# A change to a kernel

A Trainium2 kernel in raw Bass. Each change is traced through the code before it is run; then its result is given, and at the end why.

## The inputs

From the reference program:

~~~python
kernel_name = 'mk_sandwich_d1_jaxref_r4_c40fd2'
_drawn_inputs = setup_inputs
def setup_inputs(seed: int=0):
    np.random.seed(seed)
    _w = jnp.asarray
    def _L0_attn_setup():
        import jax, jax.numpy as jnp
        import numpy as np
        D, E, N, D_DELTA, D_CONV = (512, 1024, 16, 128, 4)
        B_SZ, L = (1, 512)
        EPS = 1e-05
        def _silu(x):
            return x * jax.nn.sigmoid(x)
        key = jax.random.key(seed)
        ks = jax.random.split(key, 16)
        s = lambda k, shape, scale: jax.random.normal(k, shape, dtype=jnp.float32) * scale
        return {'resid': s(ks[0], (B_SZ, L, D), 1.0), 'norm_w': jnp.ones((D,), jnp.float32), 'W_skip': s(ks[1], (D, E), D ** (-0.5)), 'W_in': s(ks[2], (D, E), D ** (-0.5)), 'conv_w': s(ks[3], (D_CONV, 1, E), D_CONV ** (-0.5)), 'conv_b': s(ks[4], (E,), 0.02), 'W_delta_1': s(ks[5], (E, D_DELTA), E ** (-0.5)), 'W_delta_2': s(ks[6], (D_DELTA, E), D_DELTA ** (-0.5)), 'b_delta_2': s(ks[7], (E,), 0.02), 'W_B': s(ks[8], (E, N), E ** (-0.5)), 'W_C': s(ks[9], (E, N), E ** (-0.5)), 'A_log': s(ks[10], (E, N), 0.5), 'W_D': jnp.ones((E,), jnp.float32), 'W_out': s(ks[11], (E, D), E ** (-0.5))}
    _L0_attn_in = _L0_attn_setup()
    def _L0_ffn_setup():
        import jax, jax.numpy as jnp
        import numpy as np
        TOP_K = 8
        key = jax.random.key(seed)
        k1, k2, k3 = jax.random.split(key, 3)
        B, S, H, E = (4, 1024, 512, 64)
        hidden_states = jax.random.normal(k1, (B, S, H), dtype=jnp.float32)
        router_weight = jax.random.normal(k2, (E, H), dtype=jnp.float32)
        router_bias = jnp.zeros((E,), dtype=jnp.float32)
        expert_bias = jax.random.normal(k3, (E, H), dtype=jnp.float32) * 0.1
        return {'hidden_states': hidden_states, 'router_weight': router_weight, 'router_bias': router_bias, 'expert_bias': expert_bias}
    _L0_ffn_in = _L0_ffn_setup()
    _d = {'L0_attn_resid': _L0_attn_in['resid'], 'L0_attn_norm_w': _L0_attn_in['norm_w'], 'L0_attn_W_skip': _L0_attn_in['W_skip'], 'L0_attn_W_in': _L0_attn_in['W_in'], 'L0_attn_conv_w': _L0_attn_in['conv_w'], 'L0_attn_conv_b': _L0_attn_in['conv_b'], 'L0_attn_W_delta_1': _L0_attn_in['W_delta_1'], 'L0_attn_W_delta_2': _L0_attn_in['W_delta_2'], 'L0_attn_b_delta_2': _L0_attn_in['b_delta_2'], 'L0_attn_W_B': _L0_attn_in['W_B'], 'L0_attn_W_C': _L0_attn_in['W_C'], 'L0_attn_A_log': _L0_attn_in['A_log'], 'L0_attn_W_D': _L0_attn_in['W_D'], 'L0_attn_W_out': _L0_attn_in['W_out'], 'L0_ffn_router_weight': _L0_ffn_in['router_weight'], 'L0_ffn_router_bias': _L0_ffn_in['router_bias'], 'L0_ffn_expert_bias': _L0_ffn_in['expert_bias']}
    _x0 = _d['L0_attn_resid']
    _d['L0_attn_resid'] = jax.random.normal(jax.random.fold_in(jax.random.key(seed), 1), (2, 2048, 512), dtype=_x0.dtype)
    del _x0
    return _d
def setup_inputs(seed=0):
    import zlib
    import numpy as np
    out = dict(_drawn_inputs(seed))
    spreads = {'L0_attn_norm_w': (1.0, 0.2), 'L0_attn_W_D': (1.0, 0.2), 'L0_ffn_router_bias': (0.0, 2.0)}
    factors = {'L0_attn_conv_b': 5.701, 'L0_attn_b_delta_2': 22.238}
    for name, (base, spread) in spreads.items():
        noise = np.random.default_rng([zlib.crc32(name.encode()), seed]).standard_normal(out[name].shape)
        drawn = base * np.exp(spread * noise) if base else spread * noise
        out[name] = jnp.asarray(drawn.astype(out[name].dtype))
    for name, factor in factors.items():
        out[name] = (out[name] * factor).astype(out[name].dtype)
    return out
~~~

## The kernel

This version passes the check below. Parts that the changes do not touch are left out, as marked.

~~~python
import concourse.bass as bass
from concourse import mybir
from contextlib import ExitStack
P = 128
D = 512
E = 1024
N = 16
DELTA = 128
TAPS = 4
EXPERTS = 64
TOP = 8
BATCH, LEN = 2, 2048
EPS = 1e-5
T = 256
CHUNKS = BATCH * LEN // T
PER_BATCH = LEN // T
TB = T // P
KD = D // P
ET = E // P
HALF = ET // 2
PAIRS = ET // 2
SLOTS = 32
SPAN = 2 * T
SB = SPAN // P
# ... lines 25 to 30 stand in the diff
        self.job, self.per, self.unit = job, per, unit
class Section:
    def __init__(self, jobs):
        self.jobs, self.seen = jobs, {}
    def value(self, signal, step, event):
# ... lines 36 to 40 left out
        before = sum(signal.job in jobs for jobs in self.jobs[:step])
        return (before * signal.per + event) * signal.unit
    def due(self, engine, signal, step, event):
        value = self.value(signal, step, event)
        key = id(engine), signal.sem.num
        if value <= self.seen.get(key, 0):
            return 0
        self.seen[key] = value
        return value
class Chain:
    def __init__(self, nc, stack, name):
        self.sem, self.count = stack.enter_context(nc.semaphore(name)), 0
    def link(self, engine, instruction):
        self.count += 1
# ... lines 55 to 61 stand in the diff
def turned_u(n):
    return n in TURNED_STATES
def before(states, s):
    return s // N * len(states) + sum(n < s % N for n in states)
def build(nc, resid, norm_w, w_skip, w_in, conv_w, conv_b, w_delta_1, w_delta_2, b_delta_2, w_b, w_c, a_log,
# ... lines 67 to 69 left out
    x_rows = resid.rearrange("b l d -> (b l) d")
    out_rows = out.rearrange("b l d -> (b l) d")
    tiles = lambda w: w.rearrange("(k p) n -> p k n", p=P)
    w_in_tiles, w_skip_tiles = tiles(w_in), tiles(w_skip)
    bc_dram = nc.dram_tensor("bc_dram", [2, 2 * N, SPAN], F32).ap()
# ... lines 75 to 80 stand in the diff
    due = sec.due
    with ExitStack() as stack:
        def sb(name, *shape):
            return stack.enter_context(nc.sbuf_tensor(name, list(shape), F32))
        win, wskip = sb("win", P, 2, KD, QE), sb("wskip", P, 2, KD, QE)
        wout = sb("wout", P, ET, D)
        wd1, wd2 = sb("wd1", P, ET, DELTA), sb("wd2", P, E)
        wbc = sb("wbc", P, ET, 2 * N)
        wrouter, ebias = sb("wrouter", P, KD, EXPERTS), sb("ebias", EXPERTS, D)
        neg_a = sb("neg_a", P, ET, N)
        taps, cbias = sb("taps", P, ET, TAPS), sb("cbias", P, ET)
        bdelta, dskip, nw = sb("bdelta", P, ET), sb("dskip", P, ET), sb("nw", P, KD)
        rbias, ones = sb("rbias", 1, EXPERTS), sb("ones", 1, P)
# ... lines 94 to 100 stand in the diff
        low = sb("low", P, T)
        delta, dx = sb("delta", P, ET, T), sb("dx", P, ET, T)
        bc_sb, b_t = sb("bc_sb", 2 * N, T), sb("b_t", P, 2, SB, N)
        delta_q, dx_q, xd_q = sb("delta_q", P, 2, 2, SPAN), sb("dx_q", P, 2, 2, SPAN), sb("xd_q", P, 2, SPAN)
        dx_t = sb("dx_t", P, 2, SB, QE)
        b_all, c_all = sb("b_all", P, 2, SPAN), sb("c_all", P, 2, 2, SPAN)
        operand = sb("operand", P, 3, 2, SPAN)
        u_t = sb("u_t", P, 2, SB, QE)
        h, hc = sb("h", P, 3, 2, SPAN), sb("hc", P, 3, 2, SPAN)
        carry = sb("carry", P, N, ET)
        y_out = sb("y_out", P, SB, QE)
        acc = sb("acc", P, 2, TB, QE)
        thg, gate = sb("thg", P, 2, 2, T), sb("gate", P, 2, 2, T)
        ys = sb("ys", P, ET, T)
        xp, z = sb("xp", P, TB, D), sb("z", P, TB, D)
        x1, h2 = sb("x1", P, TB, D), sb("h2", P, TB, D)
        o = gate[:].rearrange("p s e t -> p s (e t)")
        h2t = thg[:].rearrange("p s e (k t) -> p s (e k) t", t=P)
        rem, wt = sb("rem", P, TB, EXPERTS), sb("wt", EXPERTS, TB, P)
        top8 = sb("top8", P, TB, TOP)
        stat6 = sb("stat6", P, TB, 6)
        mvx, mvz, mvh, mvo = (sb(f"mv{n}", P, TB, 2) for n in "xzho")
        small = {n: sb(f"s_{n}", P, TB) for n in
                 ("varx", "ms", "r2", "varz", "rz", "nz", "varh", "rh", "nh", "nmx", "se", "rs", "ts", "varo", "ro", "no")}
        bank = stack.enter_context(nc.psum_tensor("bank", [P, 2, SPAN], F32))
        y_sum = stack.enter_context(nc.psum_tensor("y_sum", [P, SB, QE], F32))
        work = [stack.enter_context(nc.psum_tensor(f"work{n}", [P, 512], F32)) for n in range(4)]
        ex = work[3][:, TB * EXPERTS:2 * TB * EXPERTS].rearrange("p (b e) -> p b e", b=TB)
        signals = []
        def signal(name, job, per, unit=1):
            signals.append(Signal(nc, stack, name, job, per, unit))
            return signals[-1]
        def loads_of(name, job, per):
            return signal(name, job, per, 16)
        exp_ready, scan_done = signal("exp_ready", "scan", 2 * SLOTS), signal("scan_done", "scan", 2 * SLOTS)
        u_ready = signal("u_ready", "scan", before(PLAIN_STATES, SLOTS))
        ut_ready = signal("ut_ready", "scan", before(TURNED_STATES, SLOTS))
        ut_turned = signal("ut_turned", "scan", 2 * before(TURNED_STATES, SLOTS))
        carry_saved = signal("carry_saved", "scan", SLOTS)
        hc_ready, hc_read = signal("hc_ready", "scan", SLOTS), signal("hc_read", "scan", SLOTS)
        y_read = signal("y_read", "scan", 4)
        xd_turned = signal("xd_turned", "scan", 2)
        dxt_turned, dxt_ready = signal("dxt_turned", "scan", 4), signal("dxt_ready", "scan", 4)
        delta_loaded = [loads_of(f"delta_loaded{k}", "scan", 1) for k in range(2)]
        dx_loaded = [loads_of(f"dx_loaded{k}", "scan", 1) for k in range(2)]
# ... lines 146 to 158 stand in the diff
        th_ready, x_ready = signal("th_ready", "prep", PAIRS), signal("x_ready", "prep", PAIRS)
        low_done, low_ready = signal("low_done", "prep", 1), signal("low_ready", "prep", 1)
        bc_done, bc_ready = signal("bc_done", "prep", 1), signal("bc_ready", "prep", 1)
        bc_stored = loads_of("bc_stored", "prep", 1)
        bt_turned, bt_ready = signal("bt_turned", "prep", 1), signal("bt_ready", "prep", 1)
        z_done, z_read = signal("zd_done", "prep", PAIRS), signal("zd_read", "prep", PAIRS)
        exp_z, ln_ready = signal("exp_z", "prep", 2), signal("ln_ready", "prep", PAIRS)
        delta_ready, dx_ready = signal("delta_ready", "prep", PAIRS), signal("dx_ready", "prep", 2)
        delta_stored = [loads_of(f"delta_stored{k}", "prep", 1) for k in range(2)]
        dx_stored = [loads_of(f"dx_stored{k}", "prep", 1) for k in range(2)]
        xd_ready = signal("xd_ready", "prep", PAIRS)
        xd_stored = [loads_of(f"xd_stored{k}", "prep", 2) for k in range(2)]
        wskip_loaded = [loads_of(f"wskip_loaded{k}", "mix", 2) for k in range(2)]
        acc_loaded = [loads_of(f"acc_loaded{k}", "mix", 2) for k in range(2)]
        skip_done, thg_ready = signal("skip_done", "mix", PAIRS), signal("thg_ready", "mix", PAIRS)
        gate_ready = signal("gate_ready", "mix", PAIRS)
        y_turned, ys_ready = signal("y_turned", "mix", PAIRS), signal("ys_ready", "mix", PAIRS)
        xp_loaded, z0_ready = loads_of("xp_loaded", "mix", 1), signal("z0_ready", "mix", TB)
        out_done, z_ready = signal("out_done", "mix", TB), signal("z_ready", "mix", TB)
        var_z, nz_ready, x1_ready = (signal(n, "route", 1) for n in ("var_z", "nz_ready", "x1_ready"))
        var_h, nh_ready = signal("var_h", "route", 1), signal("nh_ready", "route", 1)
        zn_ready, h2_ready = signal("zn_ready", "route", TB), signal("h2_ready", "route", TB)
        h2_turned, h2t_ready = signal("h2_turned", "route", TB), signal("h2t_ready", "route", TB)
        logits_done, nmx_ready = signal("logits_done", "route", 1), signal("nmx_ready", "route", 1)
        e_ready, w_ready = signal("e_ready", "route", TB), signal("w_ready", "route", 1)
        w_turned, wt_ready = signal("w_turned", "route", 1), signal("wt_ready", "route", 1)
        eb_done, o_ready = signal("eb_done", "route", TB), signal("o_ready", "route", TB)
        var_o, no_ready = signal("var_o", "route", 1), signal("no_ready", "route", 1)
        on_ready, out_ready = signal("on_ready", "route", TB), signal("out_ready", "route", 1)
        out_stored = loads_of("out_stored", "route", 1)
        dve_chain, pool_chain = Chain(nc, stack, "dve_chain"), Chain(nc, stack, "pool_chain")
        loads, a_ready, ident_made, router_in, router_turned, vectors_ready, constants_made = (
            stack.enter_context(nc.semaphore(n)) for n in
# ... lines 192 to 195 left out
        vector_rows = h2[0:KD + (TAPS + 3) * ET, 0, 0:P]
# ... lines 197 to 205 left out
        with nc.Block() as block:
# ... lines 207 to 214 left out
            def _(pool):
                nc.gpsimd.memset(ident[:], 0.0).then_inc(ident_made, 1)
# ... lines 217 to 222 left out
            def _(act):
# ... lines 224 to 231 left out
                nc.scalar.activation(taps[:], turned[:, at:at + TAPS * ET].rearrange("p (k e) -> p e k", k=TAPS),
                                     ACT.Copy, scale=0.5).then_inc(vectors_ready, 1)
# ... lines 234 to 238 left out
            def _(pe):
# ... lines 240 to 244 left out
                nc.tensor.transpose(work[1][:, 0:vector_rows.shape[0]], vector_rows,
                                    ident[0:vector_rows.shape[0], 0:vector_rows.shape[0]]).then_inc(router_turned, 1)
# ... lines 247 to 251 left out
        def rows(chunk):
            return per_block(x_rows[chunk * T:(chunk + 1) * T, :])
# ... lines 254 to 262 left out
        with nc.Block() as block:
            @block.sync
            def _(sp):
# ... lines 266 to 327 left out
                def load_wskip(t, p):
                    if not (0 <= t < len(jobs) and "mix" in jobs[t]):
                        return
                    if v := due(sp, skip_done, t, p - 1):
                        sp.wait_ge(skip_done.sem, v)
# ... lines 333 to 345 left out
                def store_y(t, k):
# ... lines 347 to 351 left out
                    for p in (quarter % 2, ):
                        if v := due(sp, acc_loaded[p], 2 * stage - FIRST - 1, 2):
# ... lines 354 to 356 left out
                for t, jobs_now in enumerate(jobs):
                    i = FIRST + t
                    side, half = (i + 2) // 2 % 2, i % 2
                    part = slice(half * T, (half + 1) * T)
                    for s in range(SLOTS):
# ... lines 362 to 388 left out
                        if s in (1, 4):
                            load_wskip(t, s // 3 + 2)
                        if s in (7, 10):
                            load_wskip(t + 1, s // 3 - 2)
                        if "norm" in jobs_now and s == 13:
# ... lines 394 to 407 stand in the diff
                            sp.dma_start(xp[:], rows(i - 2)).then_inc(xp_loaded.sem, 16)
                        if "prep" in jobs_now:
                            for p in range(PAIRS):
                                if s == (17, 18, 26, 27)[p]:
                                    if v := due(sp, xd_ready, t, p + 1):
# ... lines 413 to 424 left out
                            for eh in range(2):
# ... lines 426 to 434 left out
                                if s == 28 + 2 * eh:
                                    if v := due(sp, dx_ready, t, eh + 1):
                                        sp.wait_ge(dx_ready.sem, v)
                                    for loaded in dx_loaded:
                                        if v := due(sp, loaded, t - 1 - half, 1):
# ... lines 440 to 445 stand in the diff
                        if "route" in jobs_now and s == 30:
                            if v := due(sp, out_ready, t, 1):
                                sp.wait_ge(out_ready.sem, v)
                            sp.dma_start(per_block(out_rows[(i - 3) * T:(i - 2) * T, :]), o).then_inc(
                                out_stored.sem, 16)
# ... lines 451 to 456 left out
            def _(pool):
# ... lines 458 to 467 left out
                def make_u(t, s):
                    if not (now := slot_of(t, s)):
                        return
                    t, s = now
# ... lines 472 to 484 left out
                def weigh(t, s):
                    if not (now := slot_of(t, s)):
                        return
                    t, s = now
# ... lines 489 to 496 left out
                                            c_all[:, j % 2, s % 2:s % 2 + 1].to_broadcast([P, 2, SPAN]),
                                            ALU.mult).then_inc(hc_ready.sem, 1)
                for t, jobs_now in enumerate(jobs):
                    for s in range(SLOTS):
# ... lines 501 to 512 stand in the diff
                                link(times(small["ms"][:], small["ms"][:], now[:, 2]))
                                link(rstd(small["r2"][:], small["ms"][:], small["ms"][:]))
                            if s == 18:
                                link(times(now[:, 0], now[:, 2], small["r2"][:]))
                                minus_mean_times(now[:, 3], mvx, now[:, 2])
                                minus_mean_times(now[:, 1], mvx, now[:, 0]).then_inc(s_ready.sem, 1)
                        if "prep" in jobs_now:
# ... lines 520 to 526 left out
                        if "route" in jobs_now:
# ... lines 528 to 532 left out
                            if s == 4:
# ... lines 534 to 539 left out
                                nc.gpsimd.tensor_tensor(x1[:], xp[:], z[:], ALU.add).then_inc(x1_ready.sem, 1)
# ... lines 541 to 563 left out
            def _(act):
                def scaled(to, of, scale, bias):
                    return nc.scalar.activation(to, of, ACT.Identity, bias=bias, scale=scale)
                def decay(t, s, q):
# ... lines 568 to 582 left out
                    nc.scalar.activation(to, delta_q[:, k, q], ACT.Exp,
                                         scale=neg_a[:, et, n:n + 1]).then_inc(exp_ready.sem, 1)
                def make_ut(t, s, pair):
                    if not (now := slot_of(t, s)):
                        return
                    t, s = now
# ... lines 589 to 598 left out
                    for b in (2 * pair, 2 * pair + 1):
                        last = nc.scalar.activation(u_t[:, j % 2, b], dx_t[:, k, b], ACT.Copy,
                                                    scale=b_t[:, stage % 2, b, n:n + 1])
                    if pair:
                        last.then_inc(ut_ready.sem, 1)
                def take_dxt(t, k, pair):
# ... lines 605 to 608 left out
                    nc.scalar.activation(dx_t[:, k, 2 * pair:2 * pair + 2].rearrange("p b e -> p (b e)"), work[0][:],
                                         ACT.Copy).then_inc(dxt_ready.sem, 1)
                def take_y(t, k):
# ... lines 612 to 617 left out
                    for pair in range(2):
                        part = slice(2 * pair, 2 * pair + 2)
                        nc.scalar.activation(y_out[:, part], y_sum[:, part], ACT.Copy,
                                             scale=0.5).then_inc(y_read.sem, 1)
                for t, jobs_now in enumerate(jobs):
                    i = FIRST + t
                    for s in range(SLOTS):
# ... lines 625 to 630 left out
                        if s == 1:
                            take_y(t - 1, 1)
                        if s == 17:
                            take_y(t, 0)
                        if s == 30:
# ... lines 636 to 673 stand in the diff
                                                                ACT.Copy, scale=nw[:, k + j:k + j + 1])
                                last.then_inc(rnt_ready.sem, 1)
                        if "prep" in jobs_now:
                            for p in range(PAIRS):
                                if s == 3 * p + 3:
# ... lines 679 to 686 left out
                                    for e in range(2):
                                        et = 2 * p + e
                                        last = scaled(hv[:, p % 2, e, TAPS - 1:], banks[:, e, TAPS - 1:],
# ... lines 690 to 701 left out
                                if s == (16, 17, 25, 26)[p]:
                                    if v := due(act, x_ready, t, PAIRS):
# ... lines 704 to 706 left out
                                    for e in range(2):
                                        et = 2 * p + e
                                        last = nc.scalar.activation(hv[:, p % 2, e, :], x[:, et, :], ACT.Copy,
                                                                    scale=dskip[:, et:et + 1])
                                    last.then_inc(xd_ready.sem, 1)
                                if s == (19, 21, 21, 22)[p]:
# ... lines 713 to 717 left out
                                    for e in range(2):
                                        et = 2 * p + e
                                        v = pair_bank(p)[:, e * T:(e + 1) * T]
# ... lines 721 to 724 left out
                            if s == 17:
                                if v := due(act, low_done, t, 1):
                                    act.wait_ge(low_done.sem, v)
                                if v := due(act, z_done, t - 1, PAIRS):
                                    act.wait_ge(z_done.sem, v)
                                nc.scalar.activation(low[:], work[1][:, 0:T], ACT.Copy).then_inc(low_ready.sem, 1)
                            if s == 18:
# ... lines 732 to 737 left out
                                nc.scalar.activation(bc_sb[:], work[2][0:2 * N, 0:T],
                                                     ACT.Copy).then_inc(bc_ready.sem, 1)
                            if s == 19:
                                if v := due(act, bt_turned, t, 1):
                                    act.wait_ge(bt_turned.sem, v)
                                nc.scalar.activation(b_t[:, (i + 2) // 2 % 2, i % 2 * TB:(i % 2 + 1) * TB],
                                                     work[2][:, T:T + TB * 2 * N].rearrange(
                                                         "p (b n) -> p b n", b=TB)[:, :, 0:N],
                                                     ACT.Copy).then_inc(bt_ready.sem, 1)
                            if s == 23:
                                if v := due(act, z_read, t, PAIRS):
                                    act.wait_ge(z_read.sem, v)
                                for eh in range(2):
                                    part = dx[:, eh * HALF:(eh + 1) * HALF]
                                    nc.scalar.activation(part, part, ACT.Exp, scale=-1.0).then_inc(exp_z.sem, 1)
                            for p in range(PAIRS):
# ... lines 754 to 761 left out
                        if "mix" in jobs_now:
                            for p in range(PAIRS):
                                if s == 3 * p + 1:
                                    if v := due(act, skip_done, t, p + 1):
                                        act.wait_ge(skip_done.sem, v)
                                    if v := due(act, gate_ready, t, p - 1):
                                        act.wait_ge(gate_ready.sem, v)
                                    if v := due(act, logits_done, t - 1, 1):
                                        act.wait_ge(logits_done.sem, v)
                                    nc.scalar.activation(thg[:, p % 2].rearrange("p e t -> p (e t)"),
                                                         work[3][:], ACT.Tanh,
                                                         scale=0.5).then_inc(thg_ready.sem, 1)
# ... lines 774 to 786 stand in the diff
                                    act.wait_ge(nz_ready.sem, v)
                                for b in range(TB):
                                    scaled(z[:, b], z[:, b], small["rz"][:, b:b + 1],
                                           small["nz"][:, b:b + 1]).then_inc(zn_ready.sem, 1)
                            if s == 9:
                                if v := due(act, nh_ready, t, 1):
# ... lines 793 to 800 stand in the diff
                            if s in (13, 15):
                                b = (s - 13) // 2
                                if v := due(act, h2_turned, t, b + 1):
                                    act.wait_ge(h2_turned.sem, v)
                                if v := due(act, logits_done, t - 1, 1):
                                    act.wait_ge(logits_done.sem, v)
                                if v := due(act, gate_ready, t, PAIRS):
                                    act.wait_ge(gate_ready.sem, v)
                                nc.scalar.activation(h2t[:, b].rearrange("p k t -> p (k t)"), work[3][:],
                                                     ACT.Copy).then_inc(h2t_ready.sem, 1)
                            if s == 18:
# ... lines 812 to 815 left out
                                for b in range(TB):
                                    nc.scalar.activation(ex[:, b], work[3][:, b * EXPERTS:(b + 1) * EXPERTS],
                                                         ACT.Exp, bias=small["nmx"][:, b:b + 1],
                                                         accum_out=small["se"][:, b:b + 1]).then_inc(e_ready.sem, 1)
                            if s == 21:
# ... lines 821 to 824 left out
                                nc.scalar.activation(wt[:].rearrange("e b t -> e (b t)"),
                                                     work[3][0:EXPERTS, 0:TB * P],
                                                     ACT.Copy).then_inc(wt_ready.sem, 1)
                            if s == 28:
                                if v := due(act, no_ready, t, 1):
                                    act.wait_ge(no_ready.sem, v)
                                for b in range(TB):
                                    scaled(o[:, b], o[:, b], small["ro"][:, b:b + 1],
                                           small["no"][:, b:b + 1]).then_inc(on_ready.sem, 1)
            @block.vector
            def _(dve):
                def link(instruction):
                    dve_chain.link(dve, instruction)
                def copied(to, of):
                    return nc.vector.tensor_reduce(to, of.unsqueeze(len(of.shape)), axis=AX.X, op=ALU.add)
# ... lines 840 to 846 left out
                def scan(t, s):
# ... lines 848 to 867 left out
                def save_carry(t, s):
                    if not (now := slot_of(t, s)):
                        return
                    t, s = now
# ... lines 872 to 874 left out
                    copied(carry[:, n, 2 * quarter:2 * quarter + 2],
                           h[:, number % 3, :, SPAN - 1]).then_inc(carry_saved.sem, 1)
                for t, jobs_now in enumerate(jobs):
                    i = FIRST + t
                    for s in range(SLOTS):
# ... lines 880 to 893 stand in the diff
                            if v := due(dve, s_ready, t - 1, 1):
                                dve.wait_ge(s_ready.sem, v)
                            moments(xn, mvx, var_x)
                        if "prep" in jobs_now:
                            for p in range(PAIRS):
                                if s == 3 * p + 4:
# ... lines 900 to 917 left out
                                    for k in range(TAPS - 1):
                                        reach = TAPS - 1 - k
                                        for e in range(2):
                                            et = 2 * p + e
                                            to = edge[:, et, 0:reach]
                                            done = weighed(to, banks[:, e, T - reach:], et, k,
# ... lines 924 to 926 left out
                                        for e in range(2):
                                            to = hv[:, p % 2, e, reach:]
                                            last = weighed(to, banks[:, e, 0:T - reach], 2 * p + e, k, to)
# ... lines 930 to 932 left out
                                if s == 3 * p + 6:
# ... lines 934 to 941 left out
                                    if v := due(dve, xd_ready, t - 1, PAIRS):
# ... lines 943 to 955 left out
                        if "mix" in jobs_now:
                            for p in range(PAIRS):
                                if s == 3 * p + 2:
# ... lines 959 to 964 left out
                                    nc.vector.scalar_tensor_tensor(
# ... lines 966 to 968 left out
                                        op1=ALU.mult).then_inc(gate_ready.sem, 1)
                                if s == 3 * p + 3:
                                    if v := due(dve, y_turned, t, p + 1):
                                        dve.wait_ge(y_turned.sem, v)
                                    if v := due(dve, gate_ready, t, p + 1):
                                        dve.wait_ge(gate_ready.sem, v)
# ... lines 975 to 980 left out
                            if s in (21, 30):
# ... lines 982 to 984 left out
                                if v := due(dve, z0_ready, t, TB):
                                    dve.wait_ge(z0_ready.sem, v)
                                nc.vector.tensor_tensor(z[:, b], work[0][:], z[:, b],
                                                        ALU.add).then_inc(z_ready.sem, 1)
                        if "route" in jobs_now:
# ... lines 990 to 1022 left out
                            if s in (23, 25):
# ... lines 1024 to 1032 left out
                                nc.vector.scalar_tensor_tensor(out=o[:, b], in0=h2[:, b],
                                                               scalar=small["ts"][:, b:b + 1], in1=work[3][:],
                                                               op0=ALU.mult,
                                                               op1=ALU.add).then_inc(o_ready.sem, 1)
                            if s == 25:
                                if v := due(dve, o_ready, t, TB):
                                    dve.wait_ge(o_ready.sem, v)
                                moments(o, mvo, var_o)
            @block.tensor
            def _(pe):
# ... lines 1043 to 1085 left out
                def turn_dx(t, k, pair):
# ... lines 1087 to 1097 left out
                    for b in range(2):
                        for q in range(2):
                            last = transpose(work[0][:, (2 * b + q) * P:(2 * b + q + 1) * P],
                                             dx_q[:, k, q, (2 * pair + b) * P:(2 * pair + b + 1) * P], ident[:])
                    last.then_inc(dxt_turned.sem, 1)
                for t, jobs_now in enumerate(jobs):
                    i = FIRST + t
                    for s in range(SLOTS):
# ... lines 1106 to 1111 left out
                        if "route" in jobs_now:
                            if s in (12, 14):
# ... lines 1114 to 1116 left out
                                if v := due(pe, gate_ready, t, PAIRS):
                                    pe.wait_ge(gate_ready.sem, v)
                                if b and (v := due(pe, h2t_ready, t, b)):
                                    pe.wait_ge(h2t_ready.sem, v)
                                if v := due(pe, o_ready, t - 1, TB):
                                    pe.wait_ge(o_ready.sem, v)
                                for k in range(KD):
                                    last = transpose(work[3][:, k * P:(k + 1) * P],
                                                     h2[:, b, k * P:(k + 1) * P], ident[:])
                                last.then_inc(h2_turned.sem, 1)
                            if s == 16:
                                if v := due(pe, h2t_ready, t, TB):
                                    pe.wait_ge(h2t_ready.sem, v)
                                for b in range(TB):
                                    logits = work[3][:, b * EXPERTS:(b + 1) * EXPERTS]
                                    for k in range(KD):
# ... lines 1133 to 1136 left out
                            if s == 20:
                                if v := due(pe, w_ready, t, 1):
                                    pe.wait_ge(w_ready.sem, v)
                                for b in range(TB):
                                    last = transpose(work[3][0:EXPERTS, b * P:(b + 1) * P], rem[:, b], ident[:])
                                last.then_inc(w_turned.sem, 1)
                            if s in (22, 24):
                                b = (s - 22) // 2
                                if v := due(pe, wt_ready, t, 1):
                                    pe.wait_ge(wt_ready.sem, v)
                                if b and (v := due(pe, o_ready, t, b)):
# ... lines 1148 to 1168 stand in the diff
                                pe.wait_ge(rn_ready.sem, v)
                            if v := due(pe, delta_ready, t, PAIRS):
                                pe.wait_ge(delta_ready.sem, v)
                            if v := due(pe, rnt_ready, t - 1, 2):
                                pe.wait_ge(rnt_ready.sem, v)
                            for k in range(2):
                                for b in range(TB):
                                    last = transpose(pair_bank(k0 // 2)[:, k * T + b * P:k * T + (b + 1) * P],
                                                     xn[:, b, (k0 + k) * P:(k0 + k + 1) * P], ident[:])
                            last.then_inc(rn_turned.sem, 1)
                        if "prep" in jobs_now:
                            for p in range(PAIRS):
                                if s in (3 * p + 1, 3 * p + 2):
                                    e = s - 3 * p - 1
                                    if v := due(pe, rnt_ready, t - 1, 2):
                                        pe.wait_ge(rnt_ready.sem, v)
# ... lines 1185 to 1188 left out
                                    for k in range(KD):
                                        last = matmul(pair_bank(p)[:, e * T:(e + 1) * T],
                                                      win[:, p % 2, k, e * P:(e + 1) * P],
                                                      rnt[:, k, :], start=(k == 0), stop=(k == KD - 1))
                                    if e == 1:
                                        last.then_inc(in_done.sem, 1)
                                if s == 13 + p:
                                    if v := due(pe, x_ready, t, max(p + 1, 3)):
                                        pe.wait_ge(x_ready.sem, v)
                                    if t == -2 - FIRST and p == 0:
                                        pe.wait_ge(loads, 16 * len(large_loads))
                                    for et in (2 * p, 2 * p + 1):
                                        last = matmul(work[1][:, 0:T], wd1[:, et, :], x[:, et, :],
                                                      start=(et == 0), stop=(et == ET - 1))
                                    if p == PAIRS - 1:
                                        last.then_inc(low_done.sem, 1)
                                if s == 16 + p // 2:
                                    if v := due(pe, x_ready, t, PAIRS):
                                        pe.wait_ge(x_ready.sem, v)
                                    for et in (2 * p, 2 * p + 1):
                                        last = matmul(work[2][0:2 * N, 0:T], wbc[:, et, :], x[:, et, :],
                                                      start=(et == 0), stop=(et == ET - 1))
                                    if p == PAIRS - 1:
                                        last.then_inc(bc_done.sem, 1)
                                if p == 0 and s == 19:
                                    if v := due(pe, bc_ready, t, 1):
                                        pe.wait_ge(bc_ready.sem, v)
                                    for b in range(TB):
                                        last = transpose(work[2][:, T + b * 2 * N:T + (b + 1) * 2 * N],
                                                         bc_sb[:, b * P:(b + 1) * P], ident[0:2 * N, 0:2 * N])
                                    last.then_inc(bt_turned.sem, 1)
                                if s == (18, 20, 20, 21)[p]:
# ... lines 1221 to 1226 left out
                                    for e in range(2):
                                        et = 2 * p + e
                                        last = matmul(pair_bank(p)[:, e * T:(e + 1) * T],
                                                      wd2[:, et * P:(et + 1) * P], low[:], start=True, stop=True)
                                    last.then_inc(z_done.sem, 1)
# ... lines 1232 to 1239 stand in the diff
                                        pe.wait_ge(gate_ready.sem, v)
                                    for e in range(2):
                                        for k in range(KD):
                                            last = matmul(work[3][:, e * T:(e + 1) * T],
                                                          wskip[:, p % 2, k, e * P:(e + 1) * P],
                                                          rnt_gate[:, k, :], start=(k == 0), stop=(k == KD - 1))
                                    last.then_inc(skip_done.sem, 1)
                                if s == 3 * p + 2:
# ... lines 1248 to 1255 left out
                                    for e in range(2):
                                        for b in range(TB):
                                            last = transpose(work[0][:, (2 * e + b) * P:(2 * e + b + 1) * P],
                                                             acc[:, p % 2, b, e * P:(e + 1) * P], ident[:])
                                    last.then_inc(y_turned.sem, 1)
                            if 13 <= s < 13 + ET or 22 <= s < 22 + ET:
                                b = int(s >= 22)
                                et = s - (13, 22)[b]
                                if v := due(pe, ys_ready, t, PAIRS):
# ... lines 1265 to 1267 left out
                                last = matmul(work[0][:], ys[:, et, b * P:(b + 1) * P], wout[:, et, :],
# ... lines 1269 to 1296 left out
~~~

## The check

Each version is built for the chip and then run in the instruction-level simulator with its race detector on. The run must end, and the outputs must be finite and agree with the reference within bounds. A version can fail by a data race, a semaphore race, a deadlock, NaN or inf, wrong values, a read of memory that it has not written, or a refusal by the build. The simulator fills memory that was never written with NaN and refuses most reads of bytes that still belong to an earlier tile.

## Change 1, to the kernel above

~~~diff
--- before.py
+++ after.py
@@ -25,6 +25,8 @@
 QE = 2 * P
 STAGES_PER_BATCH = LEN // SPAN
 FIRST = -3
+KEPT = 6
+NORMED = 8
 class Signal:
     def __init__(self, nc, stack, name, job, per, unit=1):
         self.sem = stack.enter_context(nc.semaphore(name))
@@ -55,7 +57,7 @@
         instruction.then_inc(self.sem, 1)
         engine.wait_ge(self.sem, self.count)
 def jobs_of(i):
-    ahead = {"norm": i + 3, "prep": i + 2, "scan": i, "regate": i - 1, "mix": i - 2, "route": i - 3}
+    ahead = {"norm": i + 3, "prep": i + 2, "scan": i, "gate": i - 1, "mix": i - 2, "route": i - 3}
     return tuple(job for job, chunk in ahead.items() if 0 <= chunk < CHUNKS)
 PLAIN_STATES = (0, 3, 5, 8, 11, 13)
 TURNED_STATES = tuple(n for n in range(N) if n not in PLAIN_STATES)
@@ -75,6 +77,7 @@
     delta_dram = nc.dram_tensor("delta_dram", [2, P, ET, SPAN], F32).ap()
     dx_dram = nc.dram_tensor("dx_dram", [2, P, ET, SPAN], F32).ap()
     xd_dram = nc.dram_tensor("xd_dram", [2, P, ET, SPAN], F32).ap()
+    rnt_dram = nc.dram_tensor("rnt_dram", [NORMED, P, KD, T], F32).ap()
     y_dram = nc.dram_tensor("y_dram", [2, 2, PAIRS, P, TB, QE], F32).ap()
     jobs = [jobs_of(i) for i in range(FIRST, CHUNKS + 3)]
     sec = Section(jobs)
@@ -94,7 +97,7 @@
         ident, mhalf = sb("ident", P, P), sb("mhalf", P, TB)
         xn = sb("xn", P, TB, D)
         rnt, rnt_gate = sb("rnt", P, KD, T), sb("rnt_gate", P, KD, T)
-        kept, kept_now = sb("kept", P, 4, 4, TB), sb("kept_now", P, 4, TB)
+        kept = sb("kept", P, KEPT, 4, TB)
         edge = sb("edge", P, ET, TAPS - 1)
         hv = sb("hv", P, 2, 2, T)
         x = sb("x", P, ET, T)
@@ -146,13 +149,12 @@
         xd_loaded, y_stored = loads_of("xd_loaded", "scan", 2), loads_of("y_stored", "scan", 2)
         b_loaded = [loads_of(f"b_loaded{k}", "scan", before(PLAIN_STATES, SLOTS) // 2) for k in range(2)]
         c_loaded = [loads_of(f"c_loaded{k}", "scan", SLOTS // 4) for k in range(2)]
-        xt_loaded, kept_moved = loads_of("xt_loaded", "regate", 1), signal("kept_moved", "regate", 1)
-        xt_normed = signal("xt_normed", "regate", TB)
-        xt_turned, gate_rnt_ready = signal("xt_turned", "regate", 2), signal("gate_rnt_ready", "regate", 2)
+        gate_rnt_loaded = loads_of("gate_rnt_loaded", "gate", 1)
         x_loaded = loads_of("x_loaded", "norm", 1)
         var_x, s_ready = signal("var_x", "norm", 1), signal("s_ready", "norm", 1)
         rn_ready = signal("rn_ready", "norm", TB)
         rn_turned, rnt_ready = signal("rn_turned", "norm", 2), signal("rnt_ready", "norm", 2)
+        rnt_stored = loads_of("rnt_stored", "norm", 1)
         win_loaded = [loads_of(f"win_loaded{k}", "prep", 2) for k in range(2)]
         in_done, xin_ready = signal("in_done", "prep", PAIRS), signal("xin_ready", "prep", PAIRS)
         conv_done, edge_ready = signal("conv_done", "prep", PAIRS), signal("edge_ready", "prep", PAIRS)
@@ -394,14 +396,12 @@
                             if v := due(sp, rn_turned, t - 1, 2):
                                 sp.wait_ge(rn_turned.sem, v)
                             sp.dma_start(xn[:], rows(i + 3)).then_inc(x_loaded.sem, 16)
-                        if "regate" in jobs_now and s == 26:
-                            if v := due(sp, o_ready, t, TB):
-                                sp.wait_ge(o_ready.sem, v)
-                            if v := due(sp, h2_turned, t, TB):
-                                sp.wait_ge(h2_turned.sem, v)
-                            if v := due(sp, xt_turned, t - 1, 2):
-                                sp.wait_ge(xt_turned.sem, v)
-                            sp.dma_start(h2[:], rows(i - 1)).then_inc(xt_loaded.sem, 16)
+                        if "gate" in jobs_now and s == 13:
+                            if v := due(sp, rnt_stored, t - 4, 1):
+                                sp.wait_ge(rnt_stored.sem, v)
+                            if v := due(sp, skip_done, t, PAIRS):
+                                sp.wait_ge(skip_done.sem, v)
+                            sp.dma_start(rnt_gate[:], rnt_dram[(i - 1) % NORMED]).then_inc(gate_rnt_loaded.sem, 16)
                         if "mix" in jobs_now and s == 8:
                             if v := due(sp, x1_ready, t, 1):
                                 sp.wait_ge(x1_ready.sem, v)
@@ -440,6 +440,12 @@
                                             sp.wait_ge(loaded.sem, v)
                                     sp.dma_start(dx_dram[side, :, of, part], dx[:, of]).then_inc(
                                                         dx_stored[eh].sem, 16)
+                        if "norm" in jobs_now and s == 31:
+                            if v := due(sp, rnt_ready, t, 2):
+                                sp.wait_ge(rnt_ready.sem, v)
+                            if v := due(sp, gate_rnt_loaded, t - NORMED + 4, 1):
+                                sp.wait_ge(gate_rnt_loaded.sem, v)
+                            sp.dma_start(rnt_dram[(i + 3) % NORMED], rnt[:]).then_inc(rnt_stored.sem, 16)
                         if s == 29 and i % 2:
                             load_quarter(t + 1, 0)
                             load_xd(t + 1, 0)
@@ -501,12 +507,12 @@
                         weigh(t, s - 1)
                         make_u(t, s + 2)
                         if "norm" in jobs_now:
-                            now = kept[:, (FIRST + t + 3) % 4]
+                            now = kept[:, (FIRST + t + 3) % KEPT]
                             if s == 16:
                                 if v := due(pool, var_x, t, 1):
                                     pool.wait_ge(var_x.sem, v)
-                                if v := due(pool, kept_moved, t, 1):
-                                    pool.wait_ge(kept_moved.sem, v)
+                                if v := due(pool, z0_ready, t - 1, TB):
+                                    pool.wait_ge(z0_ready.sem, v)
                                 link(rstd(now[:, 2], small["varx"][:], mvx[:, :, 1]))
                                 link(times(small["ms"][:], mvx[:, :, 1], now[:, 2]))
                             if s == 17:
@@ -636,38 +642,21 @@
                             take_dxt(t + 1, 0, 0)
                         if s in (4, 7):
                             take_dxt(t, 1, s // 3 - 1)
-                        if "regate" in jobs_now:
-                            if s == 28:
-                                if v := due(act, xt_loaded, t, 1):
-                                    act.wait_ge(xt_loaded.sem, v)
-                                if v := due(act, kept_moved, t, 1):
-                                    act.wait_ge(kept_moved.sem, v)
-                                for b in range(TB):
-                                    scaled(h2[:, b], h2[:, b], kept_now[:, 0, b:b + 1],
-                                           kept_now[:, 1, b:b + 1]).then_inc(xt_normed.sem, 1)
-                            if s in (30, 31):
-                                k = 2 * (s - 30)
-                                if v := due(act, xt_turned, t, k // 2 + 1):
-                                    act.wait_ge(xt_turned.sem, v)
-                                if v := due(act, skip_done, t, PAIRS):
-                                    act.wait_ge(skip_done.sem, v)
-                                for j in range(2):
-                                    last = nc.scalar.activation(rnt_gate[:, k + j, :], work[3][:, j * T:(j + 1) * T],
-                                                                ACT.Copy, scale=nw[:, k + j:k + j + 1])
-                                last.then_inc(gate_rnt_ready.sem, 1)
                         if "norm" in jobs_now:
                             if s == 20:
                                 if v := due(act, s_ready, t, 1):
                                     act.wait_ge(s_ready.sem, v)
                                 for b in range(TB):
-                                    scaled(xn[:, b], xn[:, b], kept[:, (i + 3) % 4, 0, b:b + 1],
-                                           kept[:, (i + 3) % 4, 1, b:b + 1]).then_inc(rn_ready.sem, 1)
+                                    scaled(xn[:, b], xn[:, b], kept[:, (i + 3) % KEPT, 0, b:b + 1],
+                                           kept[:, (i + 3) % KEPT, 1, b:b + 1]).then_inc(rn_ready.sem, 1)
                             if s in (29, 30):
                                 k = 2 * (s - 29)
                                 if v := due(act, rn_turned, t, k // 2 + 1):
                                     act.wait_ge(rn_turned.sem, v)
                                 if v := due(act, in_done, t, PAIRS):
                                     act.wait_ge(in_done.sem, v)
+                                if v := due(act, rnt_stored, t - 1, 1):
+                                    act.wait_ge(rnt_stored.sem, v)
                                 for j in range(2):
                                     last = nc.scalar.activation(rnt[:, k + j, :],
                                                                 pair_bank(k // 2)[:, j * T:(j + 1) * T],
@@ -774,13 +763,13 @@
                             if s == 12:
                                 if v := due(act, xp_loaded, t, 1):
                                     act.wait_ge(xp_loaded.sem, v)
-                                if v := due(act, kept_moved, t - 1, 1):
-                                    act.wait_ge(kept_moved.sem, v)
+                                if v := due(act, s_ready, t - 5, 1):
+                                    act.wait_ge(s_ready.sem, v)
                                 if v := due(act, x1_ready, t, 1):
                                     act.wait_ge(x1_ready.sem, v)
                                 for b in range(TB):
-                                    scaled(z[:, b], xp[:, b], kept_now[:, 2, b:b + 1],
-                                           kept_now[:, 3, b:b + 1]).then_inc(z0_ready.sem, 1)
+                                    scaled(z[:, b], xp[:, b], kept[:, (i - 2) % KEPT, 2, b:b + 1],
+                                           kept[:, (i - 2) % KEPT, 3, b:b + 1]).then_inc(z0_ready.sem, 1)
                         if "route" in jobs_now:
                             if s == 3:
                                 if v := due(act, nz_ready, t, 1):
@@ -793,8 +782,6 @@
                                     act.wait_ge(nh_ready.sem, v)
                                 if v := due(act, o_ready, t - 1, TB):
                                     act.wait_ge(o_ready.sem, v)
-                                if v := due(act, xt_turned, t - 1, 2):
-                                    act.wait_ge(xt_turned.sem, v)
                                 for b in range(TB):
                                     scaled(h2[:, b], x1[:, b], small["rh"][:, b:b + 1],
                                            small["nh"][:, b:b + 1]).then_inc(h2_ready.sem, 1)
@@ -880,14 +867,6 @@
                         if "scan" in jobs_now:
                             scan(t, s)
                         save_carry(t, s - 1)
-                        if "regate" in jobs_now and s == 14:
-                            if v := due(dve, z0_ready, t, TB):
-                                dve.wait_ge(z0_ready.sem, v)
-                            if v := due(dve, xt_normed, t - 1, TB):
-                                dve.wait_ge(xt_normed.sem, v)
-                            if v := due(dve, s_ready, t - 4, 1):
-                                dve.wait_ge(s_ready.sem, v)
-                            copied(kept_now[:], kept[:, (i - 1) % 4]).then_inc(kept_moved.sem, 1)
                         if "norm" in jobs_now and s == 15:
                             if v := due(dve, x_loaded, t, 1):
                                 dve.wait_ge(x_loaded.sem, v)
@@ -1148,21 +1127,6 @@
                                     pe.wait_ge(o_ready.sem, v)
                                 matmul(work[3][:], wt[:, b], ebias[:], start=True,
                                        stop=True).then_inc(eb_done.sem, 1)
-                        if "regate" in jobs_now and s in (29, 31):
-                            k0 = s - 29
-                            if v := due(pe, xt_normed, t, TB):
-                                pe.wait_ge(xt_normed.sem, v)
-                            if v := due(pe, o_ready, t, TB):
-                                pe.wait_ge(o_ready.sem, v)
-                            if v := due(pe, gate_ready, t, PAIRS):
-                                pe.wait_ge(gate_ready.sem, v)
-                            if v := due(pe, gate_rnt_ready, t, k0 // 2):
-                                pe.wait_ge(gate_rnt_ready.sem, v)
-                            for k in range(2):
-                                for b in range(TB):
-                                    last = transpose(work[3][:, k * T + b * P:k * T + (b + 1) * P],
-                                                     h2[:, b, (k0 + k) * P:(k0 + k + 1) * P], ident[:])
-                            last.then_inc(xt_turned.sem, 1)
                         if "norm" in jobs_now and s in (28, 29):
                             k0 = 2 * (s - 28)
                             if v := due(pe, rn_ready, t, TB):
@@ -1232,8 +1196,10 @@
                         if "mix" in jobs_now:
                             for p in range(PAIRS):
                                 if s == 3 * p:
-                                    if v := due(pe, gate_rnt_ready, t - 1, 2):
-                                        pe.wait_ge(gate_rnt_ready.sem, v)
+                                    if v := due(pe, gate_rnt_loaded, t - 1, 1):
+                                        pe.wait_ge(gate_rnt_loaded.sem, v)
+                                    if v := due(pe, o_ready, t - 1, TB):
+                                        pe.wait_ge(o_ready.sem, v)
                                     if v := due(pe, wskip_loaded[p % 2], t, p // 2 + 1):
                                         pe.wait_ge(wskip_loaded[p % 2].sem, v)
                                     if v := due(pe, gate_ready, t, p):
~~~

### Trace

1. The hunks in order.
 - KEPT = 6 and NORMED = 8 are added, and job "regate" becomes "gate", still chunk i-1.
 - `rnt_dram` [8, P, KD, T] is added in DRAM.
 - `kept` grows to 6 slots and `kept_now` goes.
 - Five signals go (xt_loaded, kept_moved, xt_normed, xt_turned, gate_rnt_ready); `gate_rnt_loaded` and `rnt_stored` come, both unit 16.
 - SP: the h2 reload at s 26 is replaced by an `rnt_gate` load from `rnt_dram` at s 13, and a store of `rnt` is added at s 31.
 - Pool: `kept` is indexed mod 6, and its wait becomes z0_ready at t-1.
 - ACT: the regate scaling and evacuation go; rnt writes wait for rnt_stored at t-1; z0 reads `kept` directly; the h2 write loses its xt_turned wait.
 - DVE: the kept_now copy goes.
 - PE: the regate transposes into work[3] go; the skip matmul waits on gate_rnt_loaded and o_ready at t-1.

2. Steps. With t = i + 3, chunk c is normed at t = c, gated at c+4, mixed at c+5 and routed at c+6. Norm covers t 0..15, gate 4..19, mix 5..20, route 6..21.

3. Does the gate load fetch the right slot? The store uses (i+3) % 8 = c % 8 at t = c. The load uses (i-1) % 8 = (t-4) % 8 = c % 8 at t = c+4. For c = 0: slot 0 is stored at t 0, loaded at t 4 and mixed at t 5. For c = 15: slot 7, steps 15, 19, 20. The load waits for `rnt_stored, t - 4, 1`: 16 at t 4, 256 at t 19. That counts the stores of chunks 0..c. The DRAM read after write closes on a completion count.

4. Can a store overwrite an unread slot? Chunk 8 at t 8 overwrites chunk 0, loaded at t 4. `t - NORMED + 4` = 4, wait value 16. At t 15 it is step 11, value 128, the eighth load (chunk 7), which is slot 7. Exact.

5. Is the stored content what the gate used? The old route computed x*kept0+kept1, transposed it and scaled by nw. `rnt` is xn scaled by kept[0], kept[1], transposed and scaled by nw: the same quantity. Both SBUF tiles are [P, 4, 256] and the DRAM slot is [P, KD, T]; the rows are contiguous and 128 partitions lead. SP is a legal queue for a plain copy, and the descriptors are far under 65,535 per engine.

6. rnt in SBUF. The store at s 31 waits for `rnt_ready, t, 2`. The next writer, ACT at s 29 of t+1, waits for `rnt_stored, t - 1, 1`, which names step t. It also waits for in_done t+1 for the matmuls. Both readers are covered.

7. rnt_gate in SBUF. The load at s 13 waits for skip_done t, PAIRS, so all four pairs of step t are done. PE at t+1, s 0 waits for `gate_rnt_loaded, t - 1, 1`: at t 5 this is 16, at t 20 it is 256. The first load, at t 4, finds no mix job; the old ACT code made the same query on skip_done at t 4, so `value` must return a reachable count there. Likewise queries on absent jobs, such as logits_done at step 4 from mix t 5, already occur and were not fatal.

8. Could one DMA semaphore be filled by two transfers? The Trainium skill's DMA page warns that two transfers in flight sharing one semaphore make an intermediate count ambiguous. Store t+1 needs rnt_ready t+1, which needs ACT past rnt_stored t. Load t+1 needs skip_done t+1, which needs PE past gate_rnt_loaded t. Each semaphore has one transfer in flight.

9. kept with six slots. Pool writes slot c % 6 at t = c, s 16..18. ACT reads it at t = c, s 20 and at t = c+5, s 12 through `(i - 2) % KEPT` = (t-5) % 6. Chunk c+6 overwrites it at t = c+6, s 16 after `z0_ready, t - 1, TB`, exactly the step c+5 read. For t 6: it waits for 2, chunk 0's reads. For t 15: it waits for mix step 14, chunk 9, slot 3, which is 15 % 6. A ring of five would have needed step t. Producer order: `s_ready, t - 5`, already observed by ACT at s 20 of that step, so due emits nothing and the order stands. Columns 2 and 3 are written before the s_ready increment on Pool; each core takes its own share in order and completion joins all eight.

10. Which waits left with the blocks? DVE s 14 waited for z0_ready t; at s 21 `z0_ready, t, TB` is still requested before z is read, and due now emits it there. Its s_ready t-4 is weaker than s_ready t-1 at s 15. Could Pool or DVE in route have leaned on the removed in-step waits? Steps 20 and 21 run route with neither regate nor norm, so the old code had its own cover there.

11. h2. The writer at ACT s 9 needs the previous readers: DVE through `o_ready, t - 1`, and PE through h2_turned t-1, which ACT took at s 13 and 15. The reload and its transposes are gone, so xt_turned protects nothing now.

12. work[3]. At s 29..31 the regate transposes previously carried o_ready t into the next skip matmul. The matmul at s 0 now asks for `o_ready, t - 1, TB`, covering the DVE read at s 25. The tanh reads of the previous mix are covered by gate_ready with event 0, where the count is before * 4; load_wskip's p-1 shows that negative events carry over a step. At t 6 no route has yet run, and gate_ready alone suffices.

13. Deadlock? The SP wait for skip_done at s 13 is already made at s 10, by load_wskip(t+1, 1) with event 0. The new SP stop at s 31 needs ACT s 30, hence PE s 29 and take_dxt(t+1, 0, 0). For odd i, load_quarter(t+1, 0) runs at s 29, before the stop. Loads for the next step's slots lie in left-out lines, so how far ahead they run cannot be checked; nothing printed makes ACT s 30 depend on an SP instruction after s 31. The rnt_stored wait at ACT s 29 points a step back.

14. Space: kept goes from 128 to 192 bytes and kept_now frees 32, net +32 bytes. The tiles sum to about 220,200 bytes, some 9 KB below 224 KiB (229,376), though above the page's 208 KiB; the passing version already sits there, which shows that a lower bound was not enforced. Semaphores fall by three. Whether left-out lines still name a removed signal cannot be seen.

15. Weighing. No printed fault remains. The riskiest new access is the overwrite of a `kept` slot by Pool, closed by `due(pool, z0_ready, t - 1, TB)`; next is the work[3] reuse, closed by the added o_ready wait. The residue is the SP stop at s 31 beside unseen loads. The forecast is a pass.

Verdict before the run: it passes the check (chance of passing: 87 in 100).

### Result

The version passed the check. It also gave the right result on a Trainium2 chip.

## Why change 1 passed

A near version failed with a data race:

~~~text
PsumBankConflict: PSUM bank conflict (core 0): DVE READ(work3) and the earlier PE WRITE(work3) both use PSUM bank 7, partitions 0-31, and nothing orders them: the earlier instruction is PE instruction #9500 and engine DVE is only synchronized with PE instructions through #9491.
Prior Instruction I-30482 :  PE Matmult out=[dt.float32@work3_set:[[512, 128], [1, 256]]] in=[dt.float32@rnt_gate_set+512:[[1024, 128], [1, 256]], dt.float32@wskip_set+512:[[2048, 128], [1, 128]]] start_tensor_calc=False stop_tensor_calc=False tile_size=(128, 128) tile_position=(0, 0) 
[cut]
~~~

From that version to this one:

~~~diff
--- before.py
+++ after.py
@@ -1199,4 +1199,6 @@
                                     if v := due(pe, gate_rnt_loaded, t - 1, 1):
                                         pe.wait_ge(gate_rnt_loaded.sem, v)
+                                    if v := due(pe, o_ready, t - 1, TB):
+                                        pe.wait_ge(o_ready.sem, v)
                                     if v := due(pe, wskip_loaded[p % 2], t, p // 2 + 1):
                                         pe.wait_ge(wskip_loaded[p % 2].sem, v)
~~~

The riskiest place is the reuse of `work[3]`. In route, PE puts `wt[:, b]` times `ebias` there, and DVE reads it as `in1=work[3][:]` at s 23 and 25. The next step's skip matmul writes `work[3]` at s 0. Before the change, the regate transposes at s 29 and 31 wrote the same bank and waited for `due(pe, o_ready, t, TB)`, so PE was already behind DVE's last read. The change deletes those transposes and their waits. `gate_ready`, `gate_rnt_loaded` and `wskip_loaded` do not follow that read.

The near version lacks only `due(pe, o_ready, t - 1, TB)`. Its message names a PE matmul from `rnt_gate` and `wskip` into work3, bank 7, unordered with a DVE read of work3. Offset 512 in `rnt_gate` is k = 2, and offset 512 in `wskip` is side 0, k = 2, e = 0. The DVE instruction is not printed, and is likely the `o` computation. With the wait restored, PE starts only after both `o_ready` increments of the previous route.

The deciding rule is in the message and in the Trainium skill's PSUM page: two engines on one bank and quadrant must be ordered. The page gives a collision as a hardware error; the near version on a chip is not run.

The trace in hindsight. The forecast was right. Step 12 decided it: it named the `o_ready` wait lost with the regate transposes and the added wait that replaces it, exactly the near version's gap. Recounted: the `rnt_dram` waits of 16, 128 and 256, the six-slot `kept` ring, the 32-byte growth and the tile sum of 220,232 bytes, which matches "about 220,200". Step 10's close on route's own cover is partly inferred, step 13 leaves unseen SP loads open, and step 14 leaves open whether left-out lines name a removed signal. The pass settles the build doubt and shows that the run ends.

To carry over. When a change deletes a PE block that wrote a shared PSUM bank, list the waits deleted with it and check that the next PE writer of that bank still waits for the last DVE or ACT read.
